# A change to a kernel

A Trainium2 kernel in raw Bass. Each change is traced through the code before it is run; then its result is given, and at the end why.

## The inputs

From the reference program:

~~~python
kernel_name = 'mk_gnn_preln_d2_gnn_r8_378f46'
~~~

The reference program's inputs, by name, type and shape:

~~~text
x: float32 [6250, 128]
src: int32 [200000]
dst: int32 [200000]
edge_attr_128: float32 [200000, 128]
L0_gnn_msg_W1: float32 [384, 128]
L0_gnn_msg_b1: float32 [128]
L0_gnn_msg_W2: float32 [128, 128]
L0_gnn_msg_b2: float32 [128]
L0_gnn_upd_W1: float32 [256, 128]
L0_gnn_upd_b1: float32 [128]
L0_gnn_upd_W2: float32 [128, 128]
L0_gnn_upd_b2: float32 [128]
L0_gnn_ln_gamma: float32 [128]
L0_gnn_ln_beta: float32 [128]
L1_gnn_W_l: float32 [128, 128]
L1_gnn_b_l: float32 [128]
L1_gnn_W_r: float32 [128, 128]
L1_gnn_b_r: float32 [128]
L1_gnn_att: float32 [4, 32]
L1_gnn_bias: float32 [128]
~~~

## The kernel

This version passes the check below. Parts that the changes do not touch are left out, as marked.

~~~python
from contextlib import ExitStack
import concourse.bass as bass
from concourse import mybir
F32 = mybir.dt.float32
BF16 = mybir.dt.bfloat16
I32 = mybir.dt.int32
I16 = mybir.dt.int16
U8 = mybir.dt.uint8
ALU = mybir.AluOpType
ACT = mybir.ActivationFunctionType
P = 128
J = 4
EG = P * J
W = 32
H = 4
U = 8
NTB = 7
HALF = NTB * P // 2
BIG = 1.0e30
LATE = 4
DEEP = 12
AHEAD = 6
# ... lines 23 to 30 stand in the diff
SCALED = 2
FRONT = 2
TINY = 1e-16
SENTINEL = 20000
# ... lines 35 to 37 left out
def after(eng, sem, count):
    if isinstance(count, int) and count <= 0:
        return
    eng.wait_ge(sem, count)
# ... lines 42 to 47 left out
def before(rnd, slot, k, tail):
    if tail and slot - k >= tail:
        return None
    slot -= k
    while slot < 0:
        slot += U
        rnd = rnd - 1
    if isinstance(rnd, int) and rnd < 0:
        return None
    return rnd, slot
def rounds(eng, n_groups, body, drain):
    full, rest = n_groups // U, n_groups % U
    for rnd in range(full):
# ... lines 61 to 66 left out
def staged(eng, n, late, body):
    first = min(n, late + 1)
# ... lines 69 to 77 left out
def gnn_program(nc, t):
    N = t["x"].shape[0]
    E = t["src"].shape[0]
    NT = -(-N // P)
    NI = -(-NT // NTB)
    NT = NI * NTB
# ... lines 84 to 86 left out
    G = NR * U
    NBLK = -(-G // P)
    while G % NBLK:
        NBLK += 1
    GB = G // NBLK
    LAST = N - (N // P) * P
    assert N < SENTINEL and SENTINEL < 2 ** 15 and GB <= P and GB * J <= 512
    k = Kit()
    k.N, k.E, k.NT, k.NI, k.NP, k.NW = N, E, NT, NI, NP, NW
    k.NR, k.G, k.NBLK, k.GB, k.LAST = NR, G, NBLK, GB, LAST
    k.groups = -(-E // EG)
# ... lines 98 to 102 left out
    with ExitStack() as ctx:
        def sb(name, shape, dt):
            return ctx.enter_context(nc.sbuf_tensor(name, shape, dt))
# ... lines 106 to 118 left out
        k.x_at = -(-nc.sbuf_base // 32) * 32
        k.X = sb("X", [P, NT, P], F32)
# ... lines 121 to 126 left out
        k.win_id = sb("win_id", [P, G], F32)
        k.win3_id = sb("win3_id", [P, G], F32)
        k.gen_base = sb("gen_base", [P, NW], F32)
        k.gen_win_id = sb("gen_win_id", [P, NW], F32)
        k.base_i = sb("base_i", [1, G], I32)
        k.flag_i = sb("flag_i", [1, 1], I32)
        k.ident = sb("ident", [P, P], F32)
        k.ones = sb("ones", [P, P], F32)
        k.zrow = sb("zrow", [W, P], F32)
        k.pm = sb("pm", [P, 1], F32)
# ... lines 137 to 139 left out
        k.iota_w = sb("iota_w", [P, W], F32)
# ... lines 141 to 149 left out
        k.lone = sb("lone", [P, 2, P], F32)
# ... lines 151 to 156 left out
        k.places = [w[0:1, 0:P].bitcast(I32) for w in (k.gen_base, k.gen_win_id)]
# ... lines 158 to 172 left out
        k.bias = sb("bias", [P, 1], F32)
        k.att = sb("att", [P, 1], F32)
        k.att4 = sb("att4", [P, H], F32)
        k.att_w = sb("att_w", [P, P], F32)
        k.att_wn = sb("att_wn", [P, P], F32)
        k.bank = [ctx.enter_context(nc.psum_tensor(f"bank{i}", [P, 512], F32)) for i in range(8)]
        for eng in (nc.tensor, nc.vector, nc.scalar, nc.gpsimd, nc.sync):
# ... lines 180 to 186 stand in the diff
                k.first = prelude_sems(early, k)
                with ExitStack() as other:
                    slow = Sems(nc, other)
                    k.slow = {"x": slow.named(X_SEMS, "x"), "b": slow.named(B_SEMS), "y": slow.named(Y_SEMS, "y")}
# ... lines 191 to 197 stand in the diff
                @block.sync
                def _(sp):
                    mlp.begin_sync(sp)
# ... lines 201 to 257 left out
            sems.all += early.all + slow.all
            sems.clear()
# ... lines 260 to 264 left out
def prelude_sems(sems, k):
    s = sems.named("s_pool s_src s_dst s_conv s_acc s_wt s_zt s_tops s_tp s_tcopy s_permout s_chain s_wtc s_w2t "
                   "s_w2p s_basep s_cnt s_flagp s_flag s_w1 a_xp z_acc z_bp z_b z_st a_var a_sd a_nm a_xn a_tp "
                   "a_ht a_ap a_a a_bp a_b a_hi a_r a_mid a_lo")
    s_x = [sems.one(f"s_x{n}") for n in range(len([c for c in XCUT if c < k.NT]))]
    s_ast = [sems.one(f"a_ast{q}") for q in range(2)]
    s_bst = [sems.one(f"a_bst{q}") for q in range(2)]
# ... lines 272 to 275 left out
class Sems:
# ... lines 277 to 281 left out
    def named(self, names, tag=""):
        return {n: self.one(tag + n) for n in names.split()}
    def clear(self):
        with self.nc.Block() as block:
            @block.sync
            def _(sp):
                nums = sorted({one.num for one in self.all})
                first = nums[0]
                for a, b in zip(nums, nums[1:] + [None]):
                    if b != a + 1:
                        sp.sem_clear(range(first, a + 1))
                        first = b
XCUT = (0, 4, 8, 16, 24, 32, 40)
CH = 4
def prelude(nc, t, k, ctx, sems, ring, xn, at, r1, spare, stats):
    E, G, GB, NBLK, NT = k.E, k.G, k.GB, k.NBLK, k.NT
# ... lines 298 to 304 left out
    def sb(name, shape, dt=F32):
        return ctx.enter_context(nc.sbuf_tensor(name, shape, dt))
# ... lines 307 to 327 left out
    def first(c):
# ... lines 329 to 333 left out
    def wide(c):
        return slice(0, size(c) * P)
    def loaded(c):
# ... lines 337 to 356 left out
    def col(name):
        return t[name].rearrange("(p a) -> p a", a=1)
    def row(name):
# ... lines 360 to 377 left out
    def first_sync(sp):
# ... lines 379 to 395 left out
        many = len(cuts) - 1
# ... lines 397 to 443 left out
    def general_rows_sync(sp):
        for c in range(NC):
            sp.wait_ge(s["z_b"], c + 1)
            own = slice(c * CH * P, (c * CH + size(c)) * P)
            sp.dma_start(k.tab_b[own, :].rearrange("(t p) d -> p t d", p=P), bt[1][:, 0:size(c), :]
                         ).then_inc(s["z_st"], 16)
    def first_scalar(act):
# ... lines 451 to 453 left out
        for n in range(NC + 3):
# ... lines 455 to 462 left out
            if 0 <= n - 1 < NC:
# ... lines 464 to 466 left out
                for q in range(CH - SCALED if size(c) == CH else size(c)):
                    i = c * CH + q
                    last = act.activation(xn[c % 2][:, q, :], k.X[:, i, :], ACT.Identity, scale=rs[:, i:i + 1],
                                          bias=nm[:, i:i + 1])
# ... lines 471 to 485 left out
    def first_gpsimd(pool):
# ... lines 487 to 509 left out
        def scale(c):
# ... lines 511 to 601 left out
    def first_vector(dve):
        links = [0]
        def link(ins):
            links[0] += 1
            ins.then_inc(s["s_chain"], 1)
            dve.wait_ge(s["s_chain"], links[0])
# ... lines 608 to 616 left out
        for n in range(steps):
# ... lines 618 to 664 left out
            if n == 6:
                link(dve.memset(cnt[:], 0.0))
                dve.wait_ge(s["s_conv"], 2)
                dve.scalar_tensor_tensor(out=sorted_row, in0=rows_f[:, 1, :, 1:EG], scalar=0.0,
                                         in1=rows_f[:, 1, :, 0:EG - 1], op0=ALU.add, op1=ALU.is_ge,
                                         accum_out=cnt[0:GB, 0:1])
# ... lines 671 to 678 left out
            if n == 13:
                dve.scalar_tensor_tensor(out=hit[:, 0:G - 1], in0=k.base[:, 1:G], scalar=0.0, in1=k.base[:, 0:G - 1],
                                         op0=ALU.add, op1=ALU.is_ge, accum_out=cnt[:, 4:5])
                dve.scalar_tensor_tensor(out=hit[:, G:G + k.timely],
                                         in0=k.base[:].rearrange("p (r u) -> p r u", u=U)[:, 1:k.timely + 1, LATE],
                                         scalar=0.0, in1=k.iota_t[:], op0=ALU.add, op1=ALU.is_ge,
                                         accum_out=cnt[:, 5:6])
                link(dve.scalar_tensor_tensor(out=hit[:, G + k.timely:G + k.timely + k.ahead],
                                              in0=k.base[:].rearrange("p (r u) -> p r u", u=U)[:, 0:k.ahead, U - 1],
                                              scalar=0.0, in1=k.iota_b[:], op0=ALU.add, op1=ALU.is_le,
                                              accum_out=cnt[:, 6:7]))
                dve.tensor_reduce(cnt[:, 7:8], cnt[:, 0:7], mybir.AxisListType.X, ALU.add).then_inc(s["s_cnt"], 1)
# ... lines 691 to 694 left out
        for c in range(2):
            dve.wait_ge(s["a_bp"], c + 1)
            dve.tensor_tensor(bt[c][:, 0:early(c), :],
                              p_ab[(NC + c) % 2][:, 0:early(c) * P].rearrange("p (t d) -> p t d", d=P),
                              k.b1_bc[:].unsqueeze(1).to_broadcast([P, early(c), P]), ALU.add).then_inc(s["a_b"], 1)
            dve.wait_ge(s["a_hi"], c + 1)
            dve.tensor_tensor(r1[c][:, 0:early(c), :], bt[c][:, 0:early(c), :], b3[c][:, 0:early(c), 0, :],
                              ALU.subtract).then_inc(s["a_r"], 1)
            dve.wait_ge(s["a_mid"], c + 1)
            dve.tensor_tensor(b3[c][:, 0:early(c), 2, :], r1[c][:, 0:early(c), :], b3[c][:, 0:early(c), 1, :],
                              ALU.subtract).then_inc(s["a_lo"], 1)
# ... lines 706 to 720 left out
def store_tables(eng, stored, rows, tables):
    for (tab, buf) in tables:
        eng.dma_start(tab[bass.ds(rows, NTB * P), :].rearrange("(t p) d -> p t d", p=P), buf).then_inc(stored, 16)
def edge_slots(ctx, nc, sems, tag, slots, marks, deep=U):
    def sb(name, shape, dt):
        return ctx.enter_context(nc.sbuf_tensor(f"{tag}_{name}", shape, dt))
    r = Kit()
    r.ring = sb("ring", [P, slots, J, P], F32)
    r.deep = deep
    r.got = [r.ring[:, u] for u in range(deep)]
    r.rows = [sb(f"rows{n}", [marks, 2, EG], I16) for n in range(U // 2)]
    r.row = [r.rows[u // 2][:, u % 2, :] for u in range(U)]
    r.win = [sb(f"win{u}", [3 * W, P], BF16) for u in range(U)]
    r.s_got = [sems.one(f"{tag}_got{u}") for u in range(deep)]
    r.s_in = [sems.one(f"{tag}_in{u}") for u in range(U)]
    return r
def window_starts(nc, eng, k, rnd, starts):
    if rnd not in starts:
        many = min(U, k.groups - rnd * U)
        _, values = nc.values_load_multi_w_load_instructions(
            k.base_i[0:1, rnd * U:rnd * U + many], engines=[eng.engine], min_val=0, max_val=k.NP - W,
# ... lines 742 to 744 left out
def load_rows(sp, k, r, g, u, marks):
    sp.dma_start(r.rows[u // 2][:].rearrange("p a e -> p (a e)"),
                 k.dst_rows[bass.ds(g, 2), :].rearrange("(o a) e -> o (a e)", o=1).to_broadcast([marks, 2 * EG])
                 ).then_inc(r.s_in[u], 16)
# ... lines 749 to 786 stand in the diff
def picked(k, g):
    return g % V == V - 1 and U <= g < k.groups - 1
def placed(nc, act, k, m, g):
# ... lines 790 to 792 left out
    first = U // V
    act.wait_ge(m["m_ids"], 16 * (n - first + 1))
    after(act, m["m_picked_v"], (n - 1 - first) * V)
    after(act, m["m_picked_s"], (n - 1 - first) * V)
    act.activation(k.places[n % 2], k.ids[n % 2], ACT.Copy, scale=4.0, bias=float(k.ht_at)
                   ).then_inc(m["m_places"], 1)
def pick_columns(nc, eng, k, m, g, first, many, move, done):
# ... lines 800 to 808 left out
    _, places = nc.values_load_multi_w_load_instructions(
# ... lines 810 to 814 left out
    last.then_inc(done, 1)
# ... lines 816 to 830 left out
def gather_sources(pool, k, r, s_summed, paces):
    for g in range(k.groups):
        u = g % U
        rows = -(-(k.E - g * EG) // J) if g == k.E // EG else P
# ... lines 835 to 842 left out
def gather_pairs(pool, k, r, s_turned):
    for g in range(k.groups):
        u = g % r.deep
        rows = -(-(k.E - g * EG) // J) if g == k.E // EG else P
# ... lines 847 to 854 left out
        self.groups = -(-k.E // EG)
# ... lines 856 to 863 left out
class Chain:
    def __init__(self, eng, sem, size, step):
        self.eng, self.sem, self.size, self.step, self.n = eng, sem, size, step, 0
    def link(self, ins):
        self.n += 1
        assert self.n <= self.size
        ins.then_inc(self.sem, 1)
        hold(self.eng, self.sem, self.step * self.size + self.n)
    def done(self):
# ... lines 873 to 890 left out
def edges_mlp(nc, t, k, sems):
    G, NR = k.G, k.NR
    ea = t["edge_attr_128"]
    full, rest = k.E // EG, k.E % EG
    with ExitStack() as ctx:
# ... lines 896 to 902 left out
        def sb(name, shape, dt):
            return ctx.enter_context(nc.sbuf_tensor(name, shape, dt))
        attr = [r.ring[:, U + u] for u in range(U)]
        attr_t = [sb(f"m_attr_t{q}", [P, EG], F32) for q in range(2)]
        hot_t = [sb(f"m_hot_t{q}", [P, EG], BF16) for q in range(2)]
# ... lines 908 to 932 left out
        both = slice(alone * P, k.tiles * P)
# ... lines 934 to 997 left out
        def wide(vec):
# ... lines 999 to 1008 left out
        def dve_pair(dve):
            def link(ins, done, count=alone + 1):
                ins.then_inc(s[done], 1)
                dve.wait_ge(s[done], count)
# ... lines 1013 to 1255 left out
        got = [r.got[0], r.got[1]]
# ... lines 1257 to 1306 left out
                Chain(dve, x["chain"], 1, g).link(dve.tensor_tensor(
                    pre_a[:], p_hid[0][:], got[0][:].rearrange("p j d -> p (j d)"), ALU.add))
# ... lines 1309 to 1383 left out
        def fast_tensor(pe):
            pe.wait_ge(s["m_ones"], 1)
            def sums(rnd, u, tail):
# ... lines 1387 to 1436 left out
        def fast_scalar(act):
            def rows(rnd, u, tail):
# ... lines 1439 to 1532 left out
def nodes_middle(nc, t, k, sems):
    N2 = NTB * P
    halves = [slice(0, HALF), slice(HALF, N2)]
    with ExitStack() as ctx:
        s = k.slow["b"]
        def sb(name, shape, dt=F32):
            return ctx.enter_context(nc.sbuf_tensor(name, shape, dt))
# ... lines 1540 to 1558 left out
        zt = sb("b_zT", [P, N2])
# ... lines 1560 to 1565 left out
        def both(buf, first):
# ... lines 1567 to 1624 left out
        def general_path_scalar(act):
            def body(_, at_):
# ... lines 1627 to 1640 left out
                if j is not None:
                    hold(act, s["b_nm"], j + 1)
                    for q in range(NTB):
                        last = act.activation(yn[:, q, :], tile_of(2, q), ACT.Identity, scale=rs[:, q:q + 1],
                                              bias=nm[:, q:q + 1])
                    last.then_inc(s["b_yn"], 1)
                if l is not None:
                    hold(act, s["b_xp"], l + 1)
                    hold(act, s["b_kept"], l)
                    for b, cols in enumerate(halves):
                        last = act.activation(xrt[:, cols], k.bank[6 + b][:, 0:HALF], ACT.Identity,
                                              bias=k.br[:, 0:1])
                    last.then_inc(s["b_xr"], 1)
                    for b, cols in enumerate(halves):
                        last = act.activation(xlt[:, cols], k.bank[4 + b][:, 0:HALF], ACT.Identity,
                                              bias=k.bl[:, 0:1])
# ... lines 1657 to 1666 left out
                if j is not None:
                    hold(act, s["b_nm2"], j + 1)
                    hold(act, s["b_h2p"], j)
                    for q in range(NTB):
                        last = act.activation(h2[:, q, :], k.X[:, bass.ds(j * NTB + q, 1), :], ACT.Relu,
                                              scale=rs2[:, q:q + 1], bias=nm2[:, q:q + 1])
# ... lines 1673 to 1684 left out
        def general_path_vector(dve):
            def norm_scale(var, sd_, rs_, nm_, s_sd, s_rs, s_nm, i):
# ... lines 1687 to 1689 left out
                dve.scalar_tensor_tensor(out=nm_[:], in0=var[:, :, 0], scalar=-1.0, in1=rs_[:], op0=ALU.mult,
                                         op1=ALU.mult).then_inc(s_nm, 1)
            def body(_, at_):
# ... lines 1693 to 1738 left out
                if l is not None:
# ... lines 1740 to 1750 left out
                    dve.tensor_tensor(r1[:], rrow[:], r3[:, :, 0, :], ALU.subtract).then_inc(s["b_r"], 1)
                    hold(dve, s["b_mid"], l + 1)
                    dve.tensor_tensor(r3[:, :, 2, :], r1[:], r3[:, :, 1, :], ALU.subtract).then_inc(s["b_lo"], 1)
# ... lines 1754 to 1777 left out
def edges_attention(nc, t, k, sems):
    G, NR = k.G, k.NR
    with ExitStack() as ctx:
        r = edge_slots(ctx, nc, sems, "t", DEEP, P, DEEP)
        s = {**k.both, **k.late}
        s_end = k.late["t_end"]
        rest = range(k.tiles)[max(k.NR - 4, 0):]
        def sb(name, shape, dt=F32):
# ... lines 1786 to 1793 stand in the diff
        a_row = ring("a_row", 2, [P, EG])
# ... lines 1795 to 1806 stand in the diff
        p_out = k.bank[7][:, 2 * P:3 * P]
        p_lone = k.bank[7][:, 3 * P:4 * P]
        tile_x = [sb(f"tile_x{q}", [P, P]) for q in range(2)]
        pieces = [slice(a, min(a + PIECE, k.NT)) for a in range(0, k.NT, PIECE)]
# ... lines 1811 to 1815 left out
        def tile_done(b):
            return min((b + 1) * U + LATE, k.groups) if isinstance(b, int) else (b + 1) * U + LATE
        def act_den(act, b, done=0):
            after(act, s["t_acc"], done)
# ... lines 1820 to 1825 left out
        def dve_v(dve, b):
            hold(dve, s["t_rec"], b + 1)
            dve.tensor_tensor(tile_v[:], k.acc[:, 0, bass.ds(b * P, P)], tile_rec[:], ALU.mult).then_inc(s["t_v"], 1)
        def dve_neg(dve, b):
            hold(dve, s["t_v"], b + 1)
            dve.tensor_scalar(tile_neg[:], tile_v[:], k.bias[:, 0:1], 0.0, ALU.add, ALU.min).then_inc(s["t_neg"], 1)
        def act_exp(act, b):
# ... lines 1833 to 1836 left out
            act.activation(tile_ex[:], tile_neg[:], ACT.Exp).then_inc(s["t_exp"], 1)
# ... lines 1838 to 1842 left out
        def pe_turn(pe, b):
            hold(pe, s["t_elu"], b + 1)
            hold(pe, s["t_o"], b)
            pe.transpose(p_out[:, 0:P], tile_el[:], k.ident[:]).then_inc(s["t_tp"], 1)
        def dve_o(dve, b, o, kept=None):
# ... lines 1848 to 1850 left out
            mine = k.X[:, bass.ds(b, 1), :].rearrange("p a d -> p (a d)") if kept is None else kept[:]
            dve.tensor_tensor(o[:], p_out[:, 0:P], mine, ALU.add).then_inc(s["t_o"], 1)
        def sp_store(sp, b, o, stored):
            hold(sp, s["t_o"], b + 1)
            rows = k.LAST if isinstance(b, int) and b == k.N // P else P
            sp.dma_start(t["out"][bass.ds(b * P, rows), :], o[0:rows, :]).then_inc(stored, 16)
# ... lines 1857 to 1859 left out
        def load(sp, g, u):
            if u % 2 == 0:
                load_rows(sp, k, r, g, u, P)
            n0 = window_starts(nc, sp, k, g // U, sp_starts)[u]
            sp.dma_start(r.win[u][:], k.tab_r3[bass.ds(n0, W), :, :].rearrange("w c d -> c w d")
# ... lines 1865 to 1871 stand in the diff
        y_cd = tile_x[1][:, 0:W]
        y_mneg = sb("y_mneg", [P, H])
        y_em = tile_x[1][:, 2 * W:2 * W + J * H].rearrange("p (j h) -> p j h", h=H)
        y_wt = a_edge[1][:].rearrange("p j (h w) -> p j h w", w=W)
        y_wx = a_edge[0]
        p_em = k.bank[4]
        ids = sb("y_ids", [P, 2, J], I32)
        got = [r.got[0], r.got[1]]
        top = zt[1][:, 0:k.NW]
        mg, prev, gone, mold, y_drop = (tile_x[0][:, 2 * W + n:2 * W + n + 1] for n in range(5))
        scaled = tile_x[0][:, 0:2 * W].rearrange("p (c w) -> p c w", c=2)
        def general_sync(sp):
# ... lines 1884 to 1887 left out
            def group(g):
                sp.dma_start(r.row[0], k.dst_rows[bass.ds(g, 1), :].to_broadcast([P, EG])).then_inc(y["in"], 16)
# ... lines 1890 to 1894 left out
        def general_tensor(pe):
            def group(g):
# ... lines 1897 to 1903 left out
                pe.matmul(p_e[0][:], lhsT=k.att_w[:], rhs=zt[0][:], start=True, stop=True).then_inc(y["ep"], 1)
# ... lines 1905 to 1922 left out
        def general_scalar(act):
            def group(g):
                hold(act, y["zp"], g + 1)
                act.activation(y_z02[:], p_z[0][:], ACT.Copy, scale=SLOPE).then_inc(y["z02"], 1)
                def window(w, step):
                    hold(act, y["drop"], step + 1)
                    act.activation(y_c[:], y_drop[:], ACT.Exp).then_inc(y["c"], 1)
                    hold(act, y["em"], step + 1)
                    act.activation(y_wt[:].rearrange("p j h c -> p (j h) c"),
                                   y_em[:].rearrange("p j h -> p (j h)").unsqueeze(2).to_broadcast([P, J * H, W]),
                                   ACT.Exp).then_inc(y["w"], 1)
                gen.each_window(act, g, window)
            gen.each_group(act, group)
        def general_vector(dve):
            dve.memset(k.acc[:, 1, :], 1.0).then_inc(s["t_ones"], 1)
            dve.wait_ge(s["t_ones"], 1)
            dve.wait_ge(y["m0"], 16 * H)
            dve.tensor_scalar(top[:], top[:], -1.0, None, ALU.mult).then_inc(s["t_ones"], 1)
            dve.wait_ge(s["t_ones"], 2)
            def group(g):
                general_indices(dve, k, Chain(dve, y["idx"], 2, g), ids, g)
                hold(dve, y["z02"], g + 1)
                dve.tensor_tensor(zt[0][:], p_z[0][:], y_z02[:], ALU.max).then_inc(y["z"], 1)
                hold(dve, y["ep"], g + 1)
                hold(dve, y["in"], 16 * (g + 1))
                def window(w, step):
                    chain = Chain(dve, y["chain"], 6, step)
# ... lines 1950 to 1958 stand in the diff
                    chain.link(dve.tensor_tensor(prev[:], mold[:], mg[:], ALU.max))
                    chain.link(dve.tensor_copy(m, prev[:]))
                    dve.tensor_tensor(y_drop[:], mold[:], prev[:], ALU.subtract).then_inc(y["drop"], 1)
                    dve.tensor_scalar(y_mneg[:], k.head4[:], prev[:], -1.0, ALU.mult, ALU.mult
                                      ).then_inc(y["max"], 1)
                    hold(dve, y["c"], step + 1)
                    dve.tensor_scalar(y_cd[:], k.diag_w[:], y_c[:, 0:1], None, ALU.mult)
                    hold(dve, y["emp"], step + 1)
                    dve.tensor_scalar(y_em[:].rearrange("p j h -> p (j h)"), p_em[:, 0:J * H], 0.0, None, ALU.min
                                      ).then_inc(y["em"], 1)
                    hold(dve, y["w"], step + 1)
                    dve.tensor_tensor(y_wx[:], got[0][:], y_wt[:].rearrange("p j h c -> p j (h c)"), ALU.mult
# ... lines 1971 to 1992 left out
        def last_scalar(act):
# ... lines 1994 to 1996 left out
            act.wait_ge(y["acc"], gen.groups * k.NW)
# ... lines 1998 to 2006 left out
        def fast_sync(sp):
            def body(rnd, slots, _):
                for u in slots:
                    g = rnd * U + u
                    hold(sp, s["t_zp"], g + 1 - U)
                    if u % 2 == 0:
                        hold(sp, s["t_masks"], g + 2 - U)
                    load(sp, g, u)
                    if rnd == 0 and u < len(pieces):
                        if u == 0:
                            sp.wait_ge(k.m["n_x"], k.n_tiles)
                        sp.dma_start(k.tab_x[:, pieces[u], :], k.X[:, pieces[u], :]).then_inc(s["t_kept"], 16)
                    late_fetch(sp, k, s, t["src"], g)
                    if u == 0 and rnd >= 3:
                        if rnd == 3:
                            sp.wait_ge(s["t_kept"], 16 * len(pieces))
                        after(sp, s["t_o"], rnd - 4)
                        after(sp, s["t_xl"], 16 * (rnd - 3))
                        sp.dma_start(tile_x[rnd % 2][:], k.tab_x[:, rnd - 3, :]).then_inc(s["t_xl"], 16)
# ... lines 2026 to 2033 stand in the diff
                sp_store(sp, b, end_o[n], s_end)
            after(sp, s["t_out"], 16 * looped)
            sp.wait_ge(s_end, 16 * len(rest_tiles))
# ... lines 2037 to 2039 left out
        def fast_gpsimd(pool):
            pool.wait_ge(k.m["m_sum"], k.groups)
            pool.wait_ge(k.m["n_lout"], k.n_stored)
# ... lines 2043 to 2050 stand in the diff
                    if at := before(rnd, u, 7, tail):
                        g, q = at[0] * U + at[1], at[1]
                        hold(pe, s["t_cd"], g + 1)
                        if u == 2 and not tail and rnd >= 3:
# ... lines 2055 to 2075 stand in the diff
                        hold(pe, s["t_a"], g + 1)
                        for j in range(J):
                            e = slice(j * P, (j + 1) * P)
                            last = pe.transpose(p_turn[q % 2][:, e], a_row[q % 2][:, e], k.ident[:])
                        last.then_inc(s["t_turned"], 1)
                    if at := before(rnd, u, 1, tail):
                        g, q = at[0] * U + at[1], at[1]
# ... lines 2083 to 2090 stand in the diff
                                             is_transpose=True, start=False, stop=(j == J - 1))
                        last.then_inc(s["t_zp"], 1)
            rounds(pe, k.groups, body, 9)
            for b in range(NR - 2, k.tiles):
# ... lines 2095 to 2098 left out
        def fast_scalar(act):
# ... lines 2100 to 2104 left out
            def body(rnd, slots, tail):
                for u in slots:
                    if at := before(rnd, u, 7, tail):
                        g, q = at[0] * U + at[1], at[1]
                        after(act, s["t_turned"], g + 1)
                        act.activation(a_edge[q % 2][:].rearrange("p j c -> p (j c)"), p_turn[q % 2][:], ACT.Copy
# ... lines 2111 to 2118 stand in the diff
                        act.activation(z02[q % 2][:], p_z[q % 2][:], ACT.Copy, scale=SLOPE
                                       ).then_inc(s["t_z02"], 1)
# ... lines 2121 to 2133 stand in the diff
                        act.activation(k.X[:, span, :].rearrange("p t d -> p (t d)"),
                                       k.acc[:, 0, span.start * P:span.stop * P], ACT.Copy).then_inc(s["t_lt"], 1)
                    if rnd == 1 and u == 0:
                        act.wait_ge(s["t_kept"], 16 * len(pieces))
                        span = pieces[U - 2]
# ... lines 2139 to 2149 stand in the diff
                        if u == 6:
                            act_exp(act, rnd - 2)
                    if tail and u == U + 4:
                        act_den(act, rnd - 1, tile_done(rnd - 1))
            rounds(act, k.groups, body, 9)
            act_exp(act, NR - 2)
            for b in range(NR - 1, k.tiles):
                act_den(act, b, k.groups)
# ... lines 2158 to 2160 left out
            general_scalar(act)
            last_scalar(act)
        def fast_vector(dve):
            dve.wait_ge(k.m["n_mc"], k.n_tiles)
# ... lines 2165 to 2171 stand in the diff
                dve.wait_ge(s["t_ones"], 2 * b + 1)
                dve.memset(k.acc[:, 1, span], 1.0).then_inc(s["t_ones"], 1)
            tops(0)
            def body(rnd, slots, tail):
                for u in slots:
                    if u == 3 and not tail and rnd + 1 < k.tiles:
                        tops(rnd + 1)
                    if u == 5 and not tail and rnd + 1 < k.tiles:
                        dve.wait_ge(s["t_ones"], 2 * (rnd + 2))
                    if rnd == 1 and u == 1 and not tail:
                        dve.wait_ge(s["t_lt"], len(pieces))
                    if at := before(rnd, u, 9, tail):
                        g, q = at[0] * U + at[1], at[1]
# ... lines 2185 to 2225 stand in the diff
                        dve.wait_ge(s["t_xl"], 16 * (rnd - 2))
                        dve_o(dve, rnd - 3, tile_o, tile_x[rnd % 2])
                    if tail and u == U + 4:
                        dve.wait_ge(s["t_xl"], 16 * (NR - 2))
                        dve_o(dve, rnd - 2, end_o[rnd - 2 - looped])
                    if at := before(rnd, u, 7, tail):
                        g, q = at[0] * U + at[1], at[1]
                        if not before(rnd, u, 9, tail):
                            after(dve, s["t_a"], g + 1)
                        dve.tensor_tensor(cd[q % 2][:], k.diag_w[:].unsqueeze(1).to_broadcast([P, 2, W]),
                                          den_max[q % 4][:].unsqueeze(2).to_broadcast([P, 2, W]), ALU.mult
                                          ).then_inc(s["t_cd"], 1)
                    if at := before(rnd, u, 3, tail):
                        g, q = at[0] * U + at[1], at[1]
# ... lines 2240 to 2253 stand in the diff
                        dve_elu(dve, rnd - 2)
                    if not tail and rnd >= 2:
                        if u == 5:
# ... lines 2257 to 2264 left out
            rounds(dve, k.groups, body, 9)
# ... lines 2266 to 2273 left out
            dve.wait_ge(s["t_acc"], k.groups)
# ... lines 2275 to 2308 left out
~~~

## The check

Each version is built for the chip and then run in the instruction-level simulator with its race detector on. The run must end, and the outputs must be finite and agree with the reference within bounds. A version can fail by a data race, a semaphore race, a deadlock, NaN or inf, wrong values, a read of memory that it has not written, or a refusal by the build. The simulator fills memory that was never written with NaN and refuses most reads of bytes that still belong to an earlier tile. The race detector takes semaphore waits and drains, with what follows from them, as order. Queue order serves between TensorE's matmuls and transposes, except in the row-tile case below; on another engine it does not order a compute instruction's write after an earlier compute instruction's read, whatever the distance. It also counts as data races, when nothing orders them, two engines on one PSUM bank and 32-partition quadrant, reads included; two matmuls from different row tiles of one tiling mode into one bank and quadrant; and two Pool instructions in which different Q7 cores both read or both write the same 16 partitions, the cores being counted from each operand's start partition. A wait on an engine's compute instruction covers its earlier compute instructions. Most reads of SBUF or PSUM bytes last written under another tensor's name are refused, padding included.

## Change 1, to the kernel above

~~~diff
--- before.py
+++ after.py
@@ -23,8 +23,9 @@
 V = 4
 PICKED = P // V
 BY_VECTOR = 16
-LATE_PICKED = P // U
-LATE_BY_VECTOR = 6
+VL = 4
+LATE_PICKED = P // VL
+LATE_BY_VECTOR = 12
 PIECE = 7
 SOONER = 2
 LEAD = 5
@@ -180,7 +181,7 @@
             GATES[str(eng.engine)] = sem("gate_" + str(eng.engine).split(".")[-1].lower())
         with ExitStack() as live:
             sems = Sems(nc, live)
-            k.both = sems.named("t_ones t_masks t_pen t_zp t_z02 t_z t_ep t_mg t_a t_turned t_at t_cd t_ndp t_gap t_drop t_s "
+            k.both = sems.named("t_ones t_masks t_zp t_z02 t_z t_ep t_mg t_a t_turned t_at t_cd t_ndp t_gap t_s "
                                 "t_acc t_tiny t_den t_rec t_v t_neg t_elu t_exp t_tp t_o t_out m_ones")
             with ExitStack() as begin:
                 early = Sems(nc, begin)
@@ -191,7 +192,7 @@
                     k.s_meet = slow.one("s_meet")
                 k.early = early
                 mlp = edges_mlp(nc, t, k, sems)
-            k.late = sems.named("t_end t_kept t_lt t_ids t_places t_pick_v t_pick_s t_lonep t_lone t_xl")
+            k.late = sems.named("t_end t_miss t_kept t_lt t_ids t_places t_pick_v t_pick_s t_lonep t_lone t_xl")
             middle = nodes_middle(nc, t, k, sems)
             attention = edges_attention(nc, t, k, sems)
             with nc.Block() as block:
@@ -749,38 +750,47 @@
 def landed(k, r, g):
     return 16 * sum(J - late_picked(k, a) for a in range(g % r.deep, g + 1, r.deep))
 def late_picked(k, g):
-    return g % U == U - 1 and 2 * U <= g
+    return g % VL == VL - 1 and 2 * U <= g < k.groups // U * U
+def late_number(k, v, i):
+    n = (v + i) // VL
+    return n if late_picked(k, n * VL + VL - 1) else None
+LATE_FIRST = 2 * U // VL
 def late_place(act, k, s, v):
-    n, i = (v + 5) // U, (v + 5) % U
-    if i or n < 2 or not late_picked(k, n * U + U - 1) or n >= k.groups // U:
+    n = late_number(k, v, 5)
+    if n is None or (v + 5) % VL:
         return
-    act.wait_ge(s["t_ids"], 16 * (n - 1))
-    after(act, s["t_pick_v"], (n - 3) * U)
-    after(act, s["t_pick_s"], (n - 3) * U)
+    act.wait_ge(s["t_ids"], 16 * (n - LATE_FIRST + 1))
+    after(act, s["t_pick_v"], (n - LATE_FIRST - 1) * VL)
+    after(act, s["t_pick_s"], (n - LATE_FIRST - 1) * VL)
     act.activation(k.places[n % 2], k.ids[n % 2], ACT.Copy, scale=4.0, bias=float(k.x_at)
                    ).then_inc(s["t_places"], 1)
-def late_pick(nc, eng, k, s, v, first, many, move, done):
-    n, i = (v + 4) // U, (v + 4) % U
-    if n < 2 or n >= k.groups // U:
-        return
-    if i == 0:
-        eng.wait_ge(s["t_places"], n - 1)
-        after(eng, s["t_lone"], n - 3)
-    first += i * LATE_PICKED
+def late_load(nc, eng, k, s, v, first, many):
+    n = late_number(k, v, 4)
+    if n is None:
+        return None
+    if (v + 4) % VL == 0:
+        eng.wait_ge(s["t_places"], n - LATE_FIRST + 1)
+        after(eng, s["t_lone"], n - LATE_FIRST - 1)
+    first += (v + 4) % VL * LATE_PICKED
     _, places = nc.values_load_multi_w_load_instructions(
         k.places[n % 2][:, first:first + many], engines=[eng.engine], min_val=k.x_at, max_val=k.x_at + 4 * (k.N - 1),
         skip_runtime_bounds_check_because="src names rows of the node features, as the gathers take it")
-    for q in range(many):
+    return n, first, places
+def late_move(k, loaded, move, done):
+    if loaded is None:
+        return
+    n, first, places = loaded
+    for q, place in enumerate(places):
         last = move(k.lone[:, n % 2, first + q:first + q + 1].bitcast(U8),
-                    k.X[:].rearrange("p t d -> p (t d)").bitcast(U8)[:, bass.ds(places[q] - k.x_at, 4)])
+                    k.X[:].rearrange("p t d -> p (t d)").bitcast(U8)[:, bass.ds(place - k.x_at, 4)])
     last.then_inc(done, 1)
 def late_fetch(sp, k, s, src, v):
-    n, i = (v + 7) // U, (v + 7) % U
-    if i or n < 2 or n >= k.groups // U:
+    n = late_number(k, v, 7)
+    if n is None or (v + 7) % VL:
         return
-    g = n * U + U - 1
-    after(sp, s["t_places"], n - 3)
-    after(sp, s["t_ids"], 16 * (n - 2))
+    g = n * VL + VL - 1
+    after(sp, s["t_places"], n - LATE_FIRST - 1)
+    after(sp, s["t_ids"], 16 * (n - LATE_FIRST))
     sp.dma_start(k.ids[n % 2].rearrange("o (p a) -> o p a", a=1),
                  src[g * EG:(g + 1) * EG].rearrange("(o p j) -> o p j", o=1, j=J)[:, :, J - 1:J], allow_slow_non_contiguous=True
                  ).then_inc(s["t_ids"], 16)
@@ -1786,8 +1796,8 @@
             return ctx.enter_context(nc.sbuf_tensor("t_" + name, shape, dt))
         def ring(name, n, shape, dt=F32):
             return [sb(f"{name}{q}", shape, dt) for q in range(n)]
-        hot_t = ring("hot_t", 2, [P, EG], BF16)
-        pen = ring("pen", 4, [P, EG])
+        hot_t = ring("hot_t", 4, [P, EG], BF16)
+        miss = sb("miss", [P, P], BF16)
         z02 = ring("z02", 2, [P, EG])
         zt = ring("zt", 2, [P, EG])
         logit = ring("logit", 2, [P, EG])
@@ -1795,12 +1805,10 @@
         a_edge = ring("a_edge", 2, [P, J, P])
         den_max = ring("den_max", 4, [P, 2])
         cd = ring("cd", 2, [P, 2, W])
-        gap = sb("gap", [P, W])
-        drop = ring("drop", 2, [P, 2, W])
+        gap = ring("gap", 2, [P, W])
         shrink = ring("shrink", 2, [P, 2, W])
         old = sb("old", [P, 2, W])
         new = sb("new", [P, 2, W])
-        big = sb("big", [P, 1])
         top_n = k.HT
         p_z, p_e = k.bank[0:2], k.bank[2:4]
         p_turn, p_nd = k.bank[4:6], k.bank[6:8]
@@ -1865,7 +1873,7 @@
                          ).then_inc(r.s_in[u], 16)
         gen = General(k, k.slow["y"])
         y = gen.s
-        y_wide = pen[1]
+        y_wide = a_row[1]
         y_hot = logit[1][:, 0:J * W].rearrange("p (j w) -> p j w", w=W)
         y_z02 = z02[0]
         y_c = sb("y_c", [P, 1])
@@ -1950,9 +1958,9 @@
                     m = top[:, bass.ds(w, 1)]
                     dve.tensor_scalar(y_wide[:], r.row[0], k.gen_win_id[:, bass.ds(w, 1)], None, ALU.is_equal)
                     general_hot(dve, k, y_hot, g, w)
-                    chain.link(dve.tensor_scalar(pen[0][:], r.row[0], k.gen_win_id[:, bass.ds(w, 1)], -BIG,
+                    chain.link(dve.tensor_scalar(a_row[0][:], r.row[0], k.gen_win_id[:, bass.ds(w, 1)], -BIG,
                                                  ALU.not_equal, ALU.mult))
-                    chain.link(dve.tensor_tensor_reduce(out=logit[0][:], in0=p_e[0][:], in1=pen[0][:], scale=1.0,
+                    chain.link(dve.tensor_tensor_reduce(out=logit[0][:], in0=p_e[0][:], in1=a_row[0][:], scale=1.0,
                                                         scalar=-3.0e38, op0=ALU.add, op1=ALU.max,
                                                         accum_out=mg[:]))
                     chain.link(dve.tensor_copy(mold[:], m))
@@ -2026,8 +2034,8 @@
                     if u == 4 and not (isinstance(rnd, int) and rnd < 4):
                         sp_store(sp, rnd - 4, tile_o, s["t_out"])
             rounds(sp, k.groups, body, 0)
-            sp.wait_ge(s["t_pick_v"], U * (k.groups // U - 2))
-            sp.wait_ge(s["t_pick_s"], U * (k.groups // U - 2))
+            sp.wait_ge(s["t_pick_v"], VL * (k.groups // U * U // VL - LATE_FIRST))
+            sp.wait_ge(s["t_pick_s"], VL * (k.groups // U * U // VL - LATE_FIRST))
             sp.wait_ge(s["t_xl"], 16 * (NR - 3))
             sp.dma_start(k.X[:, NR - 3:k.tiles, :], k.tab_x[:, NR - 3:k.tiles, :]).then_inc(s["t_xl"], 16)
             for n, b in enumerate(rest_tiles):
@@ -2043,8 +2051,15 @@
             gather_pairs(pool, k, r, s["t_zp"])
         def general_path_gpsimd(pool):
             general_gpsimd(pool)
+        def filled(g):
+            return -(-(k.E - g * EG) // J) if g == k.E // EG else P
+        def by_edge(wide, g):
+            if filled(g) == P:
+                return wide
+            return wide.rearrange("p (j e) -> p j e", j=J)[:, :, 0:filled(g)]
         def fast_tensor(pe):
             pe.wait_ge(k.m["n_mc"], k.n_tiles)
+            pe.wait_ge(s["t_miss"], 1)
             pe.wait_ge(k.m["n_rout"], k.n_stored)
             def body(rnd, slots, tail):
                 for u in slots:
@@ -2055,21 +2070,27 @@
                             pe_turn(pe, rnd - 3)
                         if tail and u == U + 2:
                             pe_turn(pe, rnd - 2)
-                        if u == 4 and not tail and 2 <= rnd < k.groups // U:
-                            pe.wait_ge(s["t_pick_v"], U * (rnd - 1))
-                            pe.wait_ge(s["t_pick_s"], U * (rnd - 1))
-                            pe.transpose(p_lone, k.lone[:, rnd % 2, :], k.ident[:]).then_inc(s["t_lonep"], 1)
+                        v = rnd * U + u
+                        if v % VL == 0 and not tail and late_picked(k, v + VL - 1):
+                            n = v // VL
+                            pe.wait_ge(s["t_pick_v"], VL * (n - LATE_FIRST + 1))
+                            pe.wait_ge(s["t_pick_s"], VL * (n - LATE_FIRST + 1))
+                            after(pe, s["t_lone"], n - LATE_FIRST)
+                            pe.transpose(p_lone, k.lone[:, n % 2, :], k.ident[:]).then_inc(s["t_lonep"], 1)
                         hold(pe, s["t_at"], g + 1)
+                        rows = filled(g)
                         for j in range(J):
-                            pe.matmul(p_nd[q % 2][:, 0:P], lhsT=r.got[g % r.deep][:, j, :], rhs=a_edge[q % 2][:, j, :],
+                            pe.matmul(p_nd[q % 2][:, 0:P], lhsT=r.got[g % r.deep][0:rows, j, :], rhs=a_edge[q % 2][0:rows, j, :],
                                       start=(j == 0), stop=(j == J - 1))
                         pe.matmul(p_nd[q % 2][:, P:P + 2 * W], lhsT=k.same_head[:],
                                   rhs=cd[q % 2][:].rearrange("p a w -> p (a w)"), start=True, stop=True
                                   ).then_inc(s["t_ndp"], 1)
                     if at := before(rnd, u, 3, tail):
                         g, q = at[0] * U + at[1], at[1]
+                        after(pe, s["t_mg"], g - 1)
+                        pe.matmul(p_e[q % 2][:], lhsT=miss[:], rhs=hot_t[q % 4][:], start=True, stop=False)
                         hold(pe, s["t_z"], g + 1)
-                        pe.matmul(p_e[q % 2][:], lhsT=k.att_wn[:], rhs=zt[q % 2][:], start=True, stop=True
+                        pe.matmul(p_e[q % 2][:], lhsT=k.att_wn[:], rhs=zt[q % 2][:], start=False, stop=True
                                   ).then_inc(s["t_ep"], 1)
                     if at := before(rnd, u, 5, tail):
                         g, q = at[0] * U + at[1], at[1]
@@ -2083,8 +2104,8 @@
                         hold(pe, s["t_masks"], g + 1)
                         hold(pe, r.s_got[g % DEEP], landed(k, r, g))
                         if late_picked(k, g):
-                            pe.wait_ge(s["t_lone"], g // U - 1)
-                        pe.matmul(p_z[q % 2][:], lhsT=r.win[q][:], rhs=hot_t[q % 2][0:3 * W, :],
+                            pe.wait_ge(s["t_lone"], g // VL - LATE_FIRST + 1)
+                        pe.matmul(p_z[q % 2][:], lhsT=r.win[q][:], rhs=hot_t[q % 4][0:3 * W, :],
                                   start=True, stop=False)
                         for j in range(J):
                             last = pe.matmul(p_z[q % 2][:, j * P:(j + 1) * P], lhsT=r.got[g % r.deep][:, j, :], rhs=k.ident[:],
@@ -2111,8 +2132,9 @@
                                        ).then_inc(s["t_at"], 1)
                     if at := before(rnd, u, 9, tail):
                         g, q = at[0] * U + at[1], at[1]
-                        after(act, s["t_drop"], g + 1)
-                        act.activation(shrink[q % 2][:], drop[q % 2][:], ACT.Exp).then_inc(s["t_s"], 1)
+                        after(act, s["t_gap"], 2 * g + 1)
+                        act.activation(shrink[q % 2][:, 0, :], gap[q % 2][:], ACT.Exp)
+                        act.activation(shrink[q % 2][:, 1, :], gap[q % 2][:], ACT.Exp, scale=-1.0).then_inc(s["t_s"], 1)
                     if at := before(rnd, u, 3, tail):
                         g, q = at[0] * U + at[1], at[1]
                         after(act, s["t_zp"], g + 1)
@@ -2121,13 +2143,13 @@
                     if at := before(rnd, u, 5, tail):
                         g, q = at[0] * U + at[1], at[1]
                         after(act, s["t_mg"], g + 1)
-                        act.activation(a_row[q % 2][:], logit[q % 2][:], ACT.Exp, scale=-1.0,
+                        act.activation(by_edge(a_row[q % 2][:], g), by_edge(logit[q % 2][:], g), ACT.Exp, scale=-1.0,
                                        bias=den_max[q % 4][:, 1:2], accum_out=den_max[q % 4][:, 0:1]
                                        ).then_inc(s["t_a"], 1)
-                    if at := before(rnd, u, 3, tail):
-                        g, q = at[0] * U + at[1], at[1]
-                        act.activation(pen[q % 4][:], hot_t[q % 2][:], ACT.Identity, bias=big[:, 0:1],
-                                       scale=-BIG).then_inc(s["t_pen"], 1)
+                    if not tail:
+                        if rnd == 1 and u == U // 2:
+                            act.wait_ge(s["t_lt"], len(pieces))
+                        loaded = late_load(nc, act, k, s, rnd * U + u, LATE_BY_VECTOR, LATE_PICKED - LATE_BY_VECTOR)
                     if rnd == 0 and 2 <= u and u - 2 < len(pieces):
                         act.wait_ge(s["t_kept"], 16 * len(pieces))
                         span = pieces[u - 2]
@@ -2139,11 +2161,8 @@
                         act.activation(k.X[:, span, :].rearrange("p t d -> p (t d)"),
                                        k.acc[:, 0, span.start * P:span.stop * P], ACT.Copy).then_inc(s["t_lt"], 1)
                     if not tail:
-                        if rnd == 1 and u == U // 2:
-                            act.wait_ge(s["t_lt"], len(pieces))
                         late_place(act, k, s, rnd * U + u)
-                        late_pick(nc, act, k, s, rnd * U + u, LATE_BY_VECTOR, LATE_PICKED - LATE_BY_VECTOR,
-                                  lambda out, col: act.activation(out, col, ACT.Copy), s["t_pick_s"])
+                        late_move(k, loaded, lambda out, col: act.activation(out, col, ACT.Copy), s["t_pick_s"])
                     if not tail and rnd >= 2:
                         if u == 4:
                             act_den(act, rnd - 2, tile_done(rnd - 2))
@@ -2165,7 +2184,8 @@
             dve.wait_ge(k.m["n_lout"], k.n_stored)
             dve.wait_ge(k.m["n_rout"], k.n_stored)
             dve.memset(tiny[:], TINY).then_inc(s["t_tiny"], 1)
-            dve.memset(big[:], BIG)
+            dve.tensor_scalar(miss[:].rearrange("p (h w) -> p h w", h=H), k.iota_w[:].unsqueeze(1).to_broadcast([P, H, W]),
+                              k.pm[:, 0:1], BIG, ALU.not_equal, ALU.mult).then_inc(s["t_miss"], 1)
             def tops(b):
                 span = slice(b * P, (b + 1) * P)
                 dve.tensor_copy(top_n[:, span], k.acc[:, 1, span]).then_inc(s["t_ones"], 1)
@@ -2185,41 +2205,36 @@
                         n0 = window_starts(nc, dve, k, at[0], dve_starts)[q]
                         top_w = top_n[:, bass.ds(n0, W)]
                         after(dve, s["t_ndp"], g + 1)
-                        dve.tensor_tensor(gap[:], p_nd[q % 2][:, P + W:P + 2 * W], top_w, ALU.subtract
+                        dve.tensor_tensor(gap[q % 2][:], p_nd[q % 2][:, P + W:P + 2 * W], top_w, ALU.subtract
                                           ).then_inc(s["t_gap"], 1)
                         if before(rnd, u, 7, tail):
                             after(dve, s["t_a"], g + 3)
                         dve.tensor_tensor(top_w, p_nd[q % 2][:, P + W:P + 2 * W], top_w, ALU.min)
-                        after(dve, s["t_gap"], 2 * g + 1)
-                        dve.tensor_scalar(drop[q % 2][:, 0, :], gap[:], 0.0, None, ALU.min)
-                        dve.tensor_scalar(drop[q % 2][:, 1, :], gap[:], -1.0, 0.0, ALU.mult, ALU.min
-                                          ).then_inc(s["t_drop"], 1)
-                        if u == U - 2 and not tail and 2 <= rnd < k.groups // U:
-                            dve.wait_ge(s["t_lonep"], rnd - 1)
-                            dve.tensor_copy(r.got[(rnd * U + U - 1) % DEEP][:, J - 1, :], p_lone
-                                            ).then_inc(s["t_lone"], 1)
+                        v = rnd * U + u
+                        if v % VL == 2 and not tail and late_picked(k, v + 1):
+                            dve.wait_ge(s["t_lonep"], v // VL - LATE_FIRST + 1)
+                            dve.tensor_copy(r.got[(v + 1) % DEEP][:, J - 1, :], p_lone).then_inc(s["t_lone"], 1)
                     if at := before(rnd, u, 5, tail):
                         g, q = at[0] * U + at[1], at[1]
-                        if not before(rnd, u, 3, tail):
-                            after(dve, s["t_pen"], g + 1)
                         if not before(rnd, u, 9, tail):
                             after(dve, s["t_a"], g - 1)
                         after(dve, s["t_ep"], g + 1)
-                        dve.tensor_tensor_reduce(out=logit[q % 2][:], in0=p_e[q % 2][:], in1=pen[q % 4][:],
-                                                 scale=1.0, scalar=3.0e38, op0=ALU.add, op1=ALU.min,
-                                                 accum_out=den_max[q % 4][:, 1:2]).then_inc(s["t_mg"], 1)
+                        dve.tensor_scalar(by_edge(logit[q % 2][:], g), by_edge(p_e[q % 2][:], g), 1.0, 3.0e38,
+                                          ALU.mult, ALU.min, accum_out=den_max[q % 4][:, 1:2]).then_inc(s["t_mg"], 1)
                     if at := before(rnd, u, 9, tail):
                         g, q = at[0] * U + at[1], at[1]
                         n0 = window_starts(nc, dve, k, at[0], dve_starts)[q]
                         sums = k.acc[:, :, bass.ds(n0, W)]
                         after(dve, s["t_s"], g + 1)
-                        dve.tensor_tensor(old[:], sums, shrink[q % 2][:, 0, :].unsqueeze(1)
-                                          .to_broadcast([P, 2, W]), ALU.mult)
+                        dve.scalar_tensor_tensor(out=old[:], in0=shrink[q % 2][:, 0, :].unsqueeze(1).to_broadcast([P, 2, W]),
+                                                 scalar=1.0, in1=sums, op0=ALU.min, op1=ALU.mult)
                         for h in range(H):
                             own = slice(h * W, (h + 1) * W)
-                            dve.tensor_tensor(new[own, 0, :], p_nd[q % 2][own, own], shrink[q % 2][own, 1, :], ALU.mult)
-                        dve.tensor_tensor(new[:, 1, :], p_nd[q % 2][:, P:P + W], shrink[q % 2][:, 1, :],
-                                          ALU.mult).then_inc(s["t_gap"], 1)
+                            dve.scalar_tensor_tensor(out=new[own, 0, :], in0=shrink[q % 2][own, 1, :], scalar=1.0,
+                                                     in1=p_nd[q % 2][own, own], op0=ALU.min, op1=ALU.mult)
+                        dve.scalar_tensor_tensor(out=new[:, 1, :], in0=shrink[q % 2][:, 1, :], scalar=1.0,
+                                                 in1=p_nd[q % 2][:, P:P + W], op0=ALU.min, op1=ALU.mult
+                                                 ).then_inc(s["t_gap"], 1)
                         after(dve, s["t_gap"], 2 * g + 2)
                         dve.tensor_tensor(sums, old[:], new[:], ALU.add).then_inc(s["t_acc"], 1)
                     if u == 4 and not tail and rnd >= 3:
@@ -2240,14 +2255,17 @@
                         after(dve, s["t_z02"], g + 1)
                         dve.tensor_tensor(zt[q % 2][:], p_z[q % 2][:], z02[q % 2][:], ALU.max
                                           ).then_inc(s["t_z"], 1)
+                    if not tail:
+                        loaded = late_load(nc, dve, k, s, rnd * U + u, 0, LATE_BY_VECTOR)
                     if at := before(rnd, u, 1, tail):
                         g, q = at[0] * U + at[1], at[1]
                         after(dve, r.s_in[q], n_in[q] * (at[0] + 1))
-                        after(dve, s["t_pen"], g - 1)
-                        dve.tensor_scalar(hot_t[q % 2][:], r.row[q], k.win_id[:, bass.ds(g, 1)], None,
+                        if not before(rnd, u, 5, tail):
+                            after(dve, s["t_ep"], g - 3)
+                        dve.tensor_scalar(hot_t[q % 4][:], r.row[q], k.win_id[:, bass.ds(g, 1)], None,
                                           ALU.is_equal).then_inc(s["t_masks"], 1)
                     if not tail:
-                        late_pick(nc, dve, k, s, rnd * U + u, 0, LATE_BY_VECTOR, dve.tensor_copy, s["t_pick_v"])
+                        late_move(k, loaded, dve.tensor_copy, s["t_pick_v"])
                     if u == 0 and not tail and rnd >= 3:
                         dve_elu(dve, rnd - 3)
                     if tail and u == U:
~~~

### Trace

1. Hunks, in order.
 - Constants: VL=4, LATE_PICKED=32, LATE_BY_VECTOR=12.
 - Semaphores: t_pen and t_drop go, t_miss comes.
 - Late-pick helpers: every fourth group from 16; load split from move.
 - Buffers: hot_t 2→4 deep, `miss` [P,P] BF16, gap 2 deep; pen, drop and big go.
 - General path: a_row replaces pen.
 - SP: end waits on t_pick_v and t_pick_s.
 - PE: lone transposes at v%4==0, `rows` in the nd matmuls, a `miss` matmul into p_e.
 - ACT: shrink is two Exps of gap; by_edge on a_row; late_load and late_move.
 - DVE: builds miss; new gap/shrink arithmetic; logit by tensor_scalar; hot_t wait on t_ep.

2. Pick counts. LATE_FIRST=16//4=4. The first picked group is 19, n=4. late_fetch runs at v=9, late_place at v=11, late_load/late_move at v=12..15, the PE transpose at v=16, the DVE copy at v=18, and PE uses g=19 at v=20. PE at v=16 waits `VL*(n-LATE_FIRST+1)`=4, and four increments came from v=12..15. For n=6 the place at v=19 waits 4 picks, which frees places[0]; its load at v=20 waits t_lone 1 (DVE slot 18), which frees lone[0]. Columns are i*32+0..11 on DVE and i*32+12..31 on ACT, so 128 are covered. The last n is 2*full-1, picked in slots 8*full-8 to 8*full-5. SP's end count 4*(2*full-4) equals the increments made. These counts agree.

3. ids. The fetch for n=6 at v=17 waits t_places 1 (n=4 placed at ACT slot 11) and t_ids 32. One fetch is in flight at a time, so the multiples of 16 are unambiguous. From ACT, SP slot 17 needs nothing past slot 11, so no cycle forms.

4. Does a pick read X too early? The first load on ACT is at v=12 (rnd 1, u 4), where `act.wait_ge(s["t_lt"], len(pieces))` now stands before it. DVE waits the same count at rnd 1, u 1. The moved wait still precedes the reads.

5. Bank 7: p_nd[1], p_out and p_lone share it. PE transposes p_lone at even slots v=4n, after `hold(pe, s["t_cd"], g + 1)` with g=v-7. DVE's t_cd for that group comes in DVE slot v, after its bank-7 reads for group v-9. The DVE copy at v+2 first waits t_ndp for g=v-7, then t_lonep, and it precedes its own t_cd of slot v+2, which PE needs before touching bank 7 again. In odd slots PE and DVE use bank 6. No overlap.

6. got slot. Group 19 takes got[7], last held by group 7, whose nd matmul is at PE slot 14. DVE at slot 18 has waited t_ndp for group 9, which covers it. The gather body is left out; `landed` counts J minus late_picked.

7. hot_t. DVE writes hot_t[g%4] at slot g+1; the last reader of that buffer is the miss matmul of g-4. The block before(5) in the same slot waits t_ep ≥ g-3, which is group g-4's count, and that increment sits on the att_wn matmul after the miss one. For g≤3 nothing was there. Closed by t_ep.

8. p_e. `after(pe, s["t_mg"], g - 1)` covers DVE's read of group g-2 in the same bank. The bf16 matmul starts the bank and the fp32 one adds with start=False over the same 512 columns. `miss` is written by DVE, and PE waits t_miss 1. The hot data were awaited at slot g+1 through t_masks. BIG in bf16 is finite.

9. What value does p_e hold? hot_t has 128 partitions and win_id appears to repeat per W (the filling lines are left out; the 3W rows of r.win need such copies). An edge is then hot on four partitions, so a non-matching (h,w) row gets about 4e30 and a matching row 0 plus its logit. Padding edges get no penalty, and `by_edge` drops them together with `[0:rows]` in the nd matmuls. Stale a_row columns are turned only into a_edge partitions ≥ rows, which are not read.

10. Logit: tensor_scalar with mult 1.0, min 3e38 and accum_out. The min is the last op, and den_max[:,1] is meant to be the minimum over edges. The Trainium skill does not say how accum_out chooses its reduction; nothing printed contradicts min. One PSUM input is legal.

11. Removed drop block. Ordering first: t_s used to follow t_drop, hence the min on top_w. Now ACT waits t_gap 2g+1, which sits on the gap instruction before that min. Does gap(g+1) read top_w too early? DVE later waits `2 * g + 2` on the increment of new[:,1], behind the min, so it is covered. old(g+1) against the add of g: t_s(g+2) follows the gap of g+1, which follows that add. gap[q%2] is rewritten at g+2, after t_s of g. shrink[q%2] is rewritten by ACT after t_gap 2g+1, past the reads of g-2. These are all ordered.

12. The same block by value. Before, drop was min(gap,0) and min(-gap,0), so Exp never saw a positive argument. Now `act.activation(shrink[q % 2][:, 0, :], gap[q % 2][:], ACT.Exp)` takes gap unclamped. Take a window column w that has no edge in group g: every entry of rows (h,w) is penalised, so den_max[:,1] is about 4e30. `cd` places it on the diagonal and same_head spreads it, so p_nd[:, P+W+w] is about 4e30. gap is 4e30 minus a finite top. Exp of that is +inf in fp32, which overflows near 89.

13. Do such columns occur? A window has 32 nodes, and a group of 512 destination-sorted edges need not touch all of them; the last, partly filled group makes it likelier still. Each such column writes inf into shrink[:,0]. The other Exp gives 0.

14. Is it removed later? DVE reads shrink with `scalar=1.0 ... op0=ALU.min`, so inf becomes 1 before the multiply, and the results in old, new and acc stay finite and equal to the former ones. The output values are therefore right; but an inf does turn up on the way, and no line clamps gap before the Exp.

15. Space: pen (8 KiB), one drop/gap arrangement and big go; two hot_t (2 KiB), miss and a second gap come. It shrinks. In the general path a_row[0] and a_row[1] take pen's roles, with no other printed user there.

16. Registers: ACT now holds 20 loaded places and DVE 12 across its slot; the helper's limit is not printed, and this stays a lesser risk.

17. Weighing: counts, bank 7, hot_t and, from one group to the next, top_n are closed by named waits. What remains is inf in shrink[:,0], met on every schedule once a window column lacks an edge, from the first groups on. If intermediates are tested for finiteness the version stops there; if only outputs are, the min to 1.0 saves it. The forecast is non-finite data on the way, with moderate confidence.

Verdict before the run: it produces NaN or inf (chance of passing: 46 in 100).

### Result

The version produced NaN or inf.

~~~text
NonfiniteError: dt.float32@t_gap0_set:[[32, 128], [1, 32]]_acted has 1920 nonfinite elements, 46.875%
~~~

## Trying a fix

Step 12 found the fault. `t_gap0` names `gap[0]`, and the `_acted` values are an Exp of it. The view holds 128 times 32 elements; 1920 of them is 15 columns on all 128 partitions, 46.875%, matching window columns without an edge. Both signs need a bound before ACT.

~~~diff
--- before.py
+++ after.py
@@ -182,5 +182,5 @@
         with ExitStack() as live:
             sems = Sems(nc, live)
-            k.both = sems.named("t_ones t_masks t_zp t_z02 t_z t_ep t_mg t_a t_turned t_at t_cd t_ndp t_gap t_s "
+            k.both = sems.named("t_ones t_masks t_zp t_z02 t_z t_ep t_mg t_a t_turned t_at t_cd t_ndp t_gap t_drop t_s "
                                 "t_acc t_tiny t_den t_rec t_v t_neg t_elu t_exp t_tp t_o t_out m_ones")
             with ExitStack() as begin:
@@ -2133,5 +2133,5 @@
                     if at := before(rnd, u, 9, tail):
                         g, q = at[0] * U + at[1], at[1]
-                        after(act, s["t_gap"], 2 * g + 1)
+                        after(act, s["t_drop"], g + 1)
                         act.activation(shrink[q % 2][:, 0, :], gap[q % 2][:], ACT.Exp)
                         act.activation(shrink[q % 2][:, 1, :], gap[q % 2][:], ACT.Exp, scale=-1.0).then_inc(s["t_s"], 1)
@@ -2211,4 +2211,7 @@
                             after(dve, s["t_a"], g + 3)
                         dve.tensor_tensor(top_w, p_nd[q % 2][:, P + W:P + 2 * W], top_w, ALU.min)
+                        after(dve, s["t_gap"], 2 * g + 1)
+                        dve.tensor_scalar(gap[q % 2][:], gap[q % 2][:], 80.0, -80.0, ALU.min, ALU.max
+                                          ).then_inc(s["t_drop"], 1)
                         v = rnd * U + u
                         if v % VL == 2 and not tail and late_picked(k, v + 1):
~~~

The clamp keeps both Exps below about 5.6e34, and the later min with 1.0 stays. At the bound the smaller factor is about 1.8e-35 instead of zero, negligible in the sums. DVE waits for the subtraction before the in-place clamp, and ACT waits for the clamp's `t_drop`. The buffers keep their size; one semaphore returns, so the count equals that before the change. A later fault in the accumulated minimum or the picks could still show, so passing is likely but not certain. Chance of passing: 74 in 100.

The patched version passed the check.

The run confirms that bounding `gap` before both Exps removes the overflow; the patched version was not run on a chip. The patch cures the fault. It gives up part of the change: a DVE instruction and the `t_drop` wait return between subtraction and Exp. The message does not say which of the two Exps it names, and by step 13 a column without an edge overflows only the first, so "Both signs need a bound" is unproven for -80, which was not tested alone.

## Why change 1 failed

The rule that decides the case is that an activation's own result must be finite too. The error comes from an activation's result, while the check's text asks for finite outputs and lists NaN or inf as a failure without saying where.

Before the change, `drop` bounded both arguments of Exp at 0, so neither result could exceed 1. The change put the bound behind Exp, as `op0=ALU.min` with 1.0.

By the code only the checker objects: the min with 1.0 turns inf, or any large saturated value, into 1, which is the intended factor. No chip run shows this.

The trace in hindsight. Steps 12 to 14 decided it, and they hold. The result settles the doubt of step 17 whether intermediates are tested: an activation's own result is. Steps 10 and 16 stayed open; the patched version keeps the `tensor_scalar` with `accum_out` and the same place loads, so in the simulator neither is a fault. Step 9 inferred the fourfold `win_id` from left-out lines, though the removed `pen` activation over all 128 rows supports it. Step 6 left the gather body unseen.

To carry over. When a clamp is moved from before an activation such as Exp to after it, take the largest value the argument can hold, mask penalties included, and check that the activation's own result stays finite, since this check refuses such a result even where a later min repairs it.
